# A change to a kernel

A Trainium2 kernel in raw Bass. Each change is traced through the code before it is run; then its result is given, and at the end why.

## The inputs

From the reference program:

~~~python
kernel_name = 'mk_conv_preact_d2_conv_nchw256_f65ef7'
~~~

The reference program's inputs, by name, type and shape:

~~~text
x: float32 [2, 256, 64, 64]
L0_conv_qkv_w: float32 [768, 256]
L0_conv_height_rel: float32 [127, 64]
L0_conv_width_rel: float32 [127, 64]
L1_conv_to_seq_w: float32 [256, 256]
L1_conv_to_seq_b: float32 [256]
L1_conv_in_proj_w: float32 [1024, 256]
L1_conv_conv_w: float32 [512, 4]
L1_conv_conv_b: float32 [512]
L1_conv_x_proj_w: float32 [48, 512]
L1_conv_dt_proj_w: float32 [512, 16]
L1_conv_dt_proj_b: float32 [512]
L1_conv_A_log: float32 [512, 16]
L1_conv_D: float32 [512]
L1_conv_out_proj_w: float32 [256, 512]
L1_conv_from_seq_w: float32 [256, 256]
L1_conv_from_seq_b: float32 [256]
~~~

## The kernel

This version passes the check below. Parts that the changes do not touch are left out, as marked.

~~~python
from contextlib import ExitStack
import concourse.bass as bass
from concourse import mybir
F32 = mybir.dt.float32
F32R = mybir.dt.float32r
ALU = mybir.AluOpType
ACT = mybir.ActivationFunctionType
AX = mybir.AxisListType
BATCH, C, HH, WW = 2, 256, 64, 64
L = HH * WW
P = 128
KT = C // P
EPS = 1e-5
HEADS, D = 4, 64
SCALE = float(D) ** -0.5
QB = 512
NB = L // QB
QT = QB // P
NKT = L // P
GK = 2
NG = NKT // GK
NCH = L // 512
REL = 2 * WW - 1
YQ = QB // WW
PREP_UNITS = 20
PREP_ACT, PREP_DVE, BLK_ACT = 28, 20, 3
DI, NS, DC, DR = 512, 16, 4, 16
DB = DI // P
T = 512
NC = L // T
GN_DVE = 25
def stand_apart(e, passed):
    e.sem_inc(passed, 1)
def group_norm(nc, role, e, gi, xn, loaded, s, t):
# ... lines 35 to 68 left out
GN_STATS, GN_ALL = 18, 2 * 25 - 4
def gn_stats(nc, e, b, xn, loaded, s, t):
    e.wait_ge(loaded, 16 * b + 16)
    for k in range(KT):
        for j in range(L // 512):
            nc.vector.bn_stats(t["st"][:, k, j, :], xn[:, k, j * 512:(j + 1) * 512]).then_inc(s["gn_dve"], 1)
    e.wait_ge(s["gn_dve"], b * GN_STATS + 16)
    for k in range(KT):
        nc.vector.bn_aggr(t["mv"][:, k, :], t["st"][:, k, :, :].rearrange("p a b -> p (a b)")).then_inc(s["gn_dve"], 1)
# ... lines 78 to 104 left out
def gn_tiles(sb, layer):
    return {"st": sb(layer + "_gn_stats", [P, KT, L // 512, 6]), "mv": sb(layer + "_gn_meanvar", [P, KT, 2]),
            "mg": sb(layer + "_gn_group", [P, KT, 2]), "df": sb(layer + "_gn_diff", [P, KT]), "sq": sb(layer + "_gn_square", [P, KT]),
            "va": sb(layer + "_gn_var", [P, KT]), "sd": sb(layer + "_gn_sd", [P, KT]), "rs": sb(layer + "_gn_rstd", [P, KT])}
def attention_layer(nc, x, x1, w_qk, w_v, height_rel, width_rel, key_hot, pos_hot, identity, group_mean):
    with ExitStack() as ctx:
        def sb(name, shape, dt=F32):
            return ctx.enter_context(nc.sbuf_tensor(name, shape, dt))
        def sem(name):
            return ctx.enter_context(nc.semaphore(name))
# ... lines 115 to 134 left out
        gavg = sb("a_gavg", [P, P])
        col_max = sb("a_col_max", [P, QT, HH])
        row_sum = sb("a_row_sum", [P, QT, HH])
        q_max = sb("a_q_max", [P, QT])
        r_less = sb("a_r_less", [P, QT, 3 * D])
        rh = sb("a_rh", [P, QT, 66])
        ones = sb("a_ones", [P, D])
        weighed = sb("a_weighed", [D, QB])
        rec = sb("a_rec", [P, QT])
        x_res = sb("a_x_res", [D, 2, QB])
        t = gn_tiles(sb, "a")
        t["gavg"] = gavg
        sc = ctx.enter_context(nc.psum_tensor("a_scores", [P, 2, GK, QB], F32))
        mx = ctx.enter_context(nc.psum_tensor("a_mx", [P, 2, 512], F32))
        oa = ctx.enter_context(nc.psum_tensor("a_oa", [P, QB], F32))
        mi = ctx.enter_context(nc.psum_tensor("a_mi", [P, 512], F32))
        t["gps"] = mi
        rh_ps = mx[:, 0, 0:QT * 66].rearrange("p (t r) -> p t r", t=QT)
        s = {n: sem("a_" + n) for n in ("gn_dve", "gn_pe", "gn_act")}
        const_in, x_in, wh_in = (sem("a_" + n) for n in ("const_in", "x_in", "wh_in"))
        res_in, x1_out = ([sem(f"a_{n}{k}") for k in range(2)] for n in ("res_in", "x1_out"))
        ones_set, hot_in = sem("a_ones_set"), sem("a_hot_in")
        passed = t["passed"] = sem("a_passed")
        proj_mm, prep_act, prep_dve, prep_pool = (sem("a_" + n) for n in ("proj_mm", "prep_act", "prep_dve", "prep_pool"))
        first_act, blk_act, rh_dve = (sem("a_" + n) for n in ("first_act", "blk_act", "rh_dve"))
        blk_pool, mx_mm, mx_red, rh_mm, sum_dve, max_dve, rp_dve, tr_mm, hi_act, lo_dve = (
            sem("a_" + n) for n in ("blk_pool", "mx_mm", "mx_red", "rh_mm", "sum_dve", "max_dve", "rp_dve", "tr_mm",
                                    "hi_act", "lo_dve"))
        score_mm, exp_act, lo_p, sum_pool, pv_mm, half_dve, oa_read, total_mm, rec_dve, spread_mm, norm_dve, out_pool = (
            sem("a_" + n) for n in ("score_mm", "exp_act", "lo_p", "sum_pool", "pv_mm", "half_dve", "oa_read", "total_mm",
                                    "rec_dve", "spread_mm", "norm_dve", "out_pool"))
        EXP0, LO0, SUM0 = 4, 2, 2
        def exp_count(B, g, which):
            return EXP0 + 2 * (B * NG + g) + which
        MAX_AT = {g: list(range(3 * (g - 1), min(3 * (g - 1) + 3, QT * NCH))) for g in range(1, 12)}
        N_CONST = 5
        def unit_bank(u):
            return sc[:, (u % 4) // 2, u % 2, :]
        def main_blocks(e, body):
            body(0, 0, 0, 2)
            body(0, 1, 1, 2)
            with e.Fori(1, NB // 2 - 1) as ii:
                body(ii, 0, 2, 2)
                body(ii, 1, 2, 2)
            body(NB // 2 - 1, 0, 2, 1)
            body(NB // 2 - 1, 1, 2, 0)
        block = ctx.enter_context(nc.Block())
        @block.sync
        def _(sp):
# ... lines 184 to 186 left out
            with sp.Fori(0, BATCH) as b:
                sp.wait_ge(proj_mm, b * (HEADS * PREP_UNITS))
                sp.dma_start(xn[:, :, :], x[bass.ds(b, 1), :, :].rearrange("o (k p) l -> (o p) k l", p=P)).then_inc(x_in, 16)
                with sp.Fori(0, HEADS) as h:
                    H = b * HEADS + h
                    sp.wait_ge(proj_mm, H * PREP_UNITS)
                    for k in range(KT):
                        for role in range(2):
                            sp.dma_start(w_head[:, k, 1 - role, :], w_qk[k * P:(k + 1) * P, bass.ds(h, 1), role, :]
                                         .rearrange("p o d -> p (o d)")).then_inc(wh_in, 16)
                    for i in range(NB):
                        sp.wait_ge(x1_out[i % 2], H * (8 * NB) + 16 * (i // 2))
                        sp.dma_start(x_res[:, i % 2, :], x[bass.ds(b, 1), bass.ds(h * D, D), i * QB:(i + 1) * QB]
                                     .rearrange("o c l -> (o c) l")).then_inc(res_in[i % 2], 16)
            for k in range(2):
                sp.wait_ge(x1_out[k], 8 * BATCH * HEADS * NB)
        @block.gpsimd
        def _(pool):
# ... lines 205 to 209 left out
            def q_low(H, i, sl, sums_done):
                B = H * NB + i
                pool.wait_ge(sum_pool, SUM0 + sums_done)
                pool.wait_ge(first_act, 3 * B + 2)
                stand_apart(pool, passed)
                nc.gpsimd.tensor_tensor(m_lo[0:D, sl, :], q_all[:, bass.ds(i * QB, QB)], m_hi[0:D, sl, :], ALU.subtract).then_inc(blk_pool, 1)
                pool.wait_ge(blk_pool, B + 1)
            with pool.Fori(0, BATCH) as b:
                with pool.Fori(0, HEADS) as h:
                    H = b * HEADS + h
# ... lines 220 to 224 left out
                    def finish(done, i, sl):
                        pool.wait_ge(norm_dve, done)
                        pool.wait_ge(res_in[sl], H * (8 * NB) + 8 * (i - sl) + 16)
                        stand_apart(pool, passed)
                        nc.gpsimd.tensor_tensor(x_res[:, sl, :], weighed[:, :], x_res[:, sl, :], ALU.add).then_inc(out_pool, 1)
                        pool.wait_ge(out_pool, done)
                        pool.dma_start(x1[bass.ds(b, 1), bass.ds(h * D, D), bass.ds(i * QB, QB)].rearrange("o c l -> (o c) l"),
                                       x_res[:, sl, :]).then_inc(x1_out[sl], 16)
                    def body(ii, sl, before, after):
                        i = 2 * ii + sl
                        B = H * NB + i
                        for g in range(1, NG):
                            pool.wait_ge(exp_act, exp_count(B, g, 1))
                            if g == 1:
                                if before:
                                    pool.wait_ge(total_mm, B - 1)
                                nc.gpsimd.tensor_tensor(p_sum[:, sl, :, :], probs[:, 0, :, :], probs[:, 1, :, :],
                                                        ALU.add).then_inc(sum_pool, 2)
                                if after:
                                    q_low(H, i + 1, 1 - sl, B * NG + 2)
                            else:
                                pool.wait_ge(sum_pool, SUM0 + B * NG + g)
                                nc.gpsimd.tensor_tensor(p_sum[:, sl, :, :], p_sum[:, sl, :, :], probs[:, g % 2, :, :],
                                                        ALU.add).then_inc(sum_pool, 1)
                            if g == 7 and before:
                                finish(B, i - 1, 1 - sl)
                        if not after:
                            finish(B + 1, i, sl)
                    main_blocks(pool, body)
        @block.scalar
        def _(act):
            act.sem_inc(exp_act, EXP0)
            def first_operands(H, i, sl):
                blk = bass.ds(i * QB, QB)
                act.wait_ge(rh_mm, H * NB + i)
                nc.scalar.activation(q_blk[:, :], q_all[:, blk], ACT.Copy).then_inc(first_act, 1)
                nc.scalar.activation(m_hi[0:D, sl, :], q_all[:, blk], ACT.Copy).then_inc(first_act, 1)
                nc.scalar.activation(m_hi[D:P, sl, :], w_all[D:P, blk], ACT.Copy).then_inc(first_act, 1)
            def other_operand(i, sl, n):
                blk = bass.ds(i * QB, QB)
                dst, src = ((m_lo[D:P, sl, :], q_all[:, blk]), (m_pos[0:D, sl, 0, :], w_all[0:D, blk]),
                            (m_pos[0:D, sl, 1, :], w_all[0:D, blk]))[n]
                nc.scalar.activation(dst, src, ACT.Copy).then_inc(blk_act, 1)
            with act.Fori(0, BATCH) as b:
                group_norm(nc, "scalar", act, b, xn, x_in, s, t)
                with act.Fori(0, HEADS) as h:
                    H = b * HEADS + h
                    for u in range(NCH):
                        act.wait_ge(proj_mm, H * PREP_UNITS + u + 1)
                        cols = slice(u * 512, (u + 1) * 512)
                        nc.scalar.activation(k_hl[0:D, cols], unit_bank(u)[0:D, :], ACT.Copy, scale=SCALE).then_inc(prep_act, 1)
                        nc.scalar.activation(q_all[:, cols], unit_bank(u)[D:P, :], ACT.Copy).then_inc(prep_act, 1)
                    for u in range(8, 16):
                        act.wait_ge(proj_mm, H * PREP_UNITS + u + 1)
                        nc.scalar.activation(w_all[D:P, :].rearrange("p (y x) -> p x y", x=WW)[:, 8 * (u - 8):8 * (u - 7), :],
                                             unit_bank(u)[D:P, :].rearrange("p (x y) -> p x y", x=8), ACT.Copy).then_inc(prep_act, 1)
                    act.wait_ge(prep_act, H * PREP_ACT + 24)
                    first_operands(H, 0, 0)
                    act.wait_ge(prep_dve, H * PREP_DVE + 16)
                    for n in range(3):
                        other_operand(0, 0, n)
                    for u in range(16, 20):
                        act.wait_ge(proj_mm, H * PREP_UNITS + u + 1)
                        nc.scalar.activation(v_hl[:, 8 * (u - 16):8 * (u - 15), 0:D],
                                             unit_bank(u).rearrange("p (t d) -> p t d", t=8), ACT.Copy).then_inc(prep_act, 1)
                    def r_hi(B, sl):
                        act.wait_ge(tr_mm, B + 1)
                        nc.scalar.activation(m_pos[D:P, sl, :, :], mx[D:P, :, :], ACT.Copy).then_inc(hi_act, 1)
                    first_operands(H, 1, 1)
                    r_hi(H * NB, 0)
                    def body(ii, sl, before, after):
                        i = 2 * ii + sl
                        B = H * NB + i
                        for g in range(NG):
                            act.wait_ge(score_mm, B * NG + g + 1)
                            act.wait_ge(lo_p, LO0 + B * NG + g - 1)
                            act.wait_ge(sum_pool, SUM0 + B * NG + g - 1)
                            nc.scalar.activation(probs[:, g % 2, :, :], sc[:, g % 2, :, :], ACT.Exp).then_inc(exp_act, 1)
                            nc.scalar.activation(p_hi[:, g % 4, :, :], sc[:, g % 2, :, :], ACT.Exp).then_inc(exp_act, 1)
                            if after and 1 <= g <= 3:
                                other_operand(i + 1, 1 - sl, g - 1)
                            if after and g == 13:
                                r_hi(B + 1, 1 - sl)
                            if after == 2 and g == NG - 1:
                                first_operands(H, i + 2, sl)
                    main_blocks(act, body)
        @block.vector
        def _(dve):
            dve.sem_inc(lo_p, LO0)
            with dve.Fori(0, BATCH) as b:
                group_norm(nc, "vector", dve, b, xn, x_in, s, t)
                with dve.Fori(0, HEADS) as h:
                    H = b * HEADS + h
                    for u in range(NCH):
                        dve.wait_ge(prep_act, H * PREP_ACT + 2 * u + 1)
                        cols = slice(u * 512, (u + 1) * 512)
                        nc.vector.scalar_tensor_tensor(out=k_hl[D:P, cols], in0=unit_bank(u)[0:D, :], scalar=SCALE,
                                                       in1=k_hl[0:D, cols], op0=ALU.mult, op1=ALU.subtract).then_inc(prep_dve, 1)
                    for u in range(8, 16):
                        dve.wait_ge(prep_act, H * PREP_ACT + 8 + u + 1)
                        hi, lo = (w_all[r, :].rearrange("p (y x) -> p x y", x=WW)[:, 8 * (u - 8):8 * (u - 7), :]
                                  for r in (slice(D, P), slice(0, D)))
                        nc.vector.tensor_tensor(lo, unit_bank(u)[D:P, :].rearrange("p (x y) -> p x y", x=8), hi,
                                                ALU.subtract).then_inc(prep_dve, 1)
                    def height_copy(B):
                        dve.wait_ge(rh_mm, B + 1)
                        nc.vector.tensor_copy(rh[:, :, 0:HH + 1], rh_ps[:, :, 0:HH + 1]).then_inc(rh_dve, 1)
                    def column_max(B, ks):
                        for k in ks:
                            qt, c = divmod(k, NCH)
                            dve.wait_ge(mx_mm, B * (QT * NCH) + k + 1)
                            nc.vector.tensor_reduce(col_max[:, qt, c * 8:(c + 1) * 8],
                                                    mx[:, k % 2, :].rearrange("p (y x) -> p y x", x=WW), AX.X, ALU.max).then_inc(mx_red, 1)
                    def less_max(B):
                        dve.wait_ge(rh_dve, B + 1)
                        dve.wait_ge(mx_red, B * (QT * NCH) + QT * NCH)
                        for half in range(2):
                            r = slice(half * D, half * D + D)
                            nc.vector.tensor_tensor(row_sum[r, :, :], rh[r, :, 1 - half:1 - half + HH], col_max[r, :, :], ALU.add).then_inc(sum_dve, 1)
                        dve.wait_ge(sum_dve, 2 * B + 2)
                        nc.vector.tensor_reduce(q_max[:, :], row_sum[:, :, :], AX.X, ALU.max).then_inc(max_dve, 1)
                        dve.wait_ge(max_dve, B + 1)
                        for half in range(2):
                            r = slice(half * D, half * D + D)
                            for kh in range(2):
                                c0 = 1 - half + kh * 32
                                nc.vector.tensor_tensor(r_less[r, :, D + kh * D:2 * D + kh * D].rearrange("p t (a y) -> p t a y", a=2),
                                                        rh[r, :, c0:c0 + 32].unsqueeze(2).to_broadcast([D, QT, 2, 32]),
                                                        q_max[r, :].unsqueeze(2).unsqueeze(3).to_broadcast([D, QT, 2, 32]),
                                                        ALU.subtract).then_inc(rp_dve, 1)
                    def r_lo(B, sl):
                        dve.wait_ge(hi_act, B + 1)
                        nc.vector.tensor_tensor(m_pos[96:P, sl, :, :], mx[96:P, :, :], m_pos[96:P, sl, :, :], ALU.subtract).then_inc(lo_dve, 1)
                    def low_probs(B, g):
                        dve.wait_ge(exp_act, exp_count(B, g, 2))
                        nc.vector.tensor_tensor(p_lo[:, g % 4, :, :], probs[:, g % 2, :, :], p_hi[:, g % 4, :, :],
                                                ALU.subtract).then_inc(lo_p, 1)
                    def take_weighed(done):
                        dve.wait_ge(pv_mm, done * NG)
                        dve.wait_ge(out_pool, done - 1)
                        nc.vector.tensor_copy(weighed[:, :], oa[D:P, :]).then_inc(half_dve, 1)
                        dve.wait_ge(half_dve, done)
                        nc.vector.tensor_tensor(weighed[:, :], oa[0:D, :], weighed[:, :], ALU.add).then_inc(oa_read, 1)
                    def invert_totals(done):
                        dve.wait_ge(total_mm, done)
                        nc.vector.reciprocal(rec[:, :], mi[:, 0:QT]).then_inc(rec_dve, 1)
                    def normalise(done):
                        dve.wait_ge(spread_mm, done)
                        dve.wait_ge(oa_read, done)
                        nc.vector.tensor_tensor(weighed[:, :], weighed[:, :], mi[0:D, :], ALU.mult).then_inc(norm_dve, 1)
                    height_copy(H * NB)
                    for u in range(16, 20):
                        column_max(H * NB, range((u - 16) * NCH, (u - 15) * NCH))
                        dve.wait_ge(prep_act, H * PREP_ACT + 8 + u + 1)
                        v8 = v_hl[:, 8 * (u - 16):8 * (u - 15), :]
                        nc.vector.tensor_tensor(v8[:, :, D:P], unit_bank(u).rearrange("p (t d) -> p t d", t=8), v8[:, :, 0:D],
                                                ALU.subtract).then_inc(prep_dve, 1)
                    less_max(H * NB)
                    r_lo(H * NB, 0)
                    def body(ii, sl, before, after):
                        i = 2 * ii + sl
                        B = H * NB + i
                        for g in range(NG):
                            if after and g == 1:
                                height_copy(B + 1)
                            if after:
                                column_max(B + 1, MAX_AT.get(g, []))
                            if after and g == 12:
                                less_max(B + 1)
                            if g >= 1:
                                low_probs(B, g - 1)
                            elif before:
                                low_probs(B - 1, NG - 1)
                            if before and g == 1:
                                take_weighed(B)
                            if before and g == 3:
                                invert_totals(B)
                            if before and g == 5:
                                normalise(B)
                            if after and g == 14:
                                r_lo(B + 1, 1 - sl)
                        if not after:
                            low_probs(B, NG - 1)
                            take_weighed(B + 1)
                            invert_totals(B + 1)
                            normalise(B + 1)
                    main_blocks(dve, body)
        @block.tensor
        def _(pe):
            pe.wait_ge(const_in, 16 * N_CONST)
            pe.wait_ge(hot_in, 32)
            pe.wait_ge(ones_set, 2)
            with pe.Fori(0, BATCH) as b:
                group_norm(nc, "tensor", pe, b, xn, x_in, s, t)
                pe.wait_ge(s["gn_dve"], b * GN_DVE + GN_DVE)
                stand_apart(pe, passed)
                with pe.Fori(0, HEADS) as h:
                    H = b * HEADS + h
                    pe.wait_ge(wh_in, H * 64 + 64)
                    pe.wait_ge(exp_act, exp_count(H * NB, -1, 2))
                    def bank_free(u):
                        if u >= 4:
                            if u < 12:
                                pe.wait_ge(prep_act, H * PREP_ACT + 2 * (u - 4) + 2)
                            pe.wait_ge(prep_dve, H * PREP_DVE + u - 4 + 1)
                    for u in range(NCH):
                        bank_free(u)
                        for k in range(KT):
                            mm = nc.tensor.matmul(unit_bank(u), w_head[:, k, :, :].rearrange("p a d -> p (a d)"),
# ... lines 434 to 436 left out
                    for u in range(8, 16):
                        bank_free(u)
                        stand_apart(pe, passed)
                        for j in range(8):
                            xq = (u - 8) * 8 + j
                            mm = nc.tensor.matmul(unit_bank(u)[D:P, j * HH:(j + 1) * HH], wrel[:, WW - 1 - xq:2 * WW - 1 - xq],
                                                  q_all[:, :].rearrange("p (y x) -> p x y", x=WW)[:, xq, :], start=True, stop=True)
                        mm.then_inc(proj_mm, 1)
                    def value_tile(u, j):
                        tok = slice(((u - 16) * 8 + j) * P, ((u - 16) * 8 + j + 1) * P)
                        for k in range(KT):
                            mm = nc.tensor.matmul(unit_bank(u)[:, j * D:(j + 1) * D], xn[:, k, tok],
                                                  w_val[:, k, bass.ds(h * D, D)], start=(k == 0), stop=(k == KT - 1))
                        if j == 7:
                            mm.then_inc(proj_mm, 1)
                    def height_logits(B, i):
                        pe.wait_ge(first_act, 3 * B + 1)
                        pe.wait_ge(lo_dve, B)
                        for qt in range(QT):
                            win = hrel[:, bass.ds(WW - 2 - 2 * qt - i * YQ, HH + 1)]
                            mm = nc.tensor.matmul(rh_ps[:, qt, 0:HH + 1], q_blk[:, qt * P:(qt + 1) * P], win, start=True, stop=True)
                        mm.then_inc(rh_mm, 1)
                    def max_scores(B, sl, k):
                        qt, c = divmod(k, NCH)
                        if k == 0:
                            pe.wait_ge(first_act, 3 * B + 3)
                            pe.wait_ge(rh_dve, B + 1)
                        elif k >= 2:
                            pe.wait_ge(mx_red, B * (QT * NCH) + k - 1)
                        nc.tensor.matmul(mx[:, k % 2, :], m_hi[:, sl, qt * P:(qt + 1) * P], k_pos[:, c * 512:(c + 1) * 512],
                                         start=True, stop=True).then_inc(mx_mm, 1)
                    def turn(B):
                        pe.wait_ge(rp_dve, 4 * B + 4)
                        for half in range(2):
                            for qt in range(QT):
                                mm = nc.tensor.transpose(mx[:, half, qt * P:(qt + 1) * P], r_less[:, qt, half * D:half * D + P], ident[:, :])
                        mm.then_inc(tr_mm, 1)
                    def scores(B, g, j, sl):
                        kt = g * GK + j
                        keys = slice(kt * P, (kt + 1) * P)
                        half, kp = divmod(kt, NKT // 2)
                        if j == 0:
                            pe.wait_ge(exp_act, exp_count(B, g - 2, 2))
                        nc.tensor.matmul(sc[:, g % 2, j, :], k_pos[:, keys], m_hi[:, sl, :], start=True, stop=False)
                        nc.tensor.matmul(sc[:, g % 2, j, :], k_hl[:, keys], m_lo[:, sl, :], start=False, stop=False)
                        mm = nc.tensor.matmul(sc[:, g % 2, j, :], pos[:, kp * P:(kp + 1) * P], m_pos[:, sl, half, :],
                                              start=False, stop=True)
                        if j == GK - 1:
                            mm.then_inc(score_mm, 1)
                    def weigh(B, g, part):
                        if part == 0:
                            pe.wait_ge(exp_act, exp_count(B, g, 2))
                            if g == 0:
                                pe.wait_ge(oa_read, B)
                        else:
                            pe.wait_ge(lo_p, LO0 + B * NG + g + 1)
                        for j in range(GK):
                            kt = g * GK + j
                            mm = nc.tensor.matmul(oa[:, :], v_hl[:, kt, :], (p_hi, p_lo)[part][:, g % 4, j, :],
                                                  start=(kt == 0 and part == 0), stop=(kt == NKT - 1 and part == 1))
                        if part == 1:
                            mm.then_inc(pv_mm, 1)
                    def totals(done, sl):
                        pe.wait_ge(sum_pool, SUM0 + done * NG)
                        pe.wait_ge(norm_dve, done - 1)
                        for qt in range(QT):
                            for j in range(GK):
                                mm = nc.tensor.matmul(mi[:, qt:qt + 1], p_sum[:, sl, j, qt * P:(qt + 1) * P], ones[:, 0:1],
                                                      start=(j == 0), stop=(j == GK - 1))
                        mm.then_inc(total_mm, 1)
                    def spread(done):
                        pe.wait_ge(rec_dve, done)
                        for qt in range(QT):
                            mm = nc.tensor.matmul(mi[0:D, qt * P:(qt + 1) * P], rec[:, qt:qt + 1].to_broadcast([P, D]), ident[:, :],
                                                  start=True, stop=True)
                        mm.then_inc(spread_mm, 1)
                    height_logits(H * NB, 0)
                    pe.wait_ge(prep_pool, H * NCH + NCH)
                    for u in range(16, 20):
                        bank_free(u)
                        for j in range(8):
                            max_scores(H * NB, 0, (u - 16) * NCH + j)
                            value_tile(u, j)
                    turn(H * NB)
                    pe.wait_ge(prep_dve, H * PREP_DVE + PREP_DVE)
                    stand_apart(pe, passed)
                    def body(ii, sl, before, after):
                        i = 2 * ii + sl
                        B = H * NB + i
                        pe.wait_ge(lo_dve, B + 1)
                        pe.wait_ge(blk_act, B * BLK_ACT + BLK_ACT)
                        pe.wait_ge(blk_pool, B + 1)
                        stand_apart(pe, passed)
                        for g in range(NG):
                            ks = list(MAX_AT.get(g, [])) if after else []
                            def one_max():
                                if ks:
                                    max_scores(B + 1, 1 - sl, ks.pop(0))
                            back = (B, g - 2) if g >= 2 else (B - 1, NG - 2 + g) if before else None
                            scores(B, g, 0, sl)
                            one_max()
                            scores(B, g, 1, sl)
                            if after and g == 0:
                                height_logits(B + 1, i + 1)
                            if back:
                                weigh(*back, 0)
                            one_max()
                            if back:
                                weigh(*back, 1)
                            one_max()
                            if before and g == 2:
                                totals(B, 1 - sl)
                            if before and g == 4:
                                spread(B)
                            if after and g == 13:
                                turn(B + 1)
                        if not after:
                            for g in (NG - 2, NG - 1):
                                weigh(B, g, 0)
                                weigh(B, g, 1)
                            totals(B + 1, sl)
                            spread(B + 1)
                    main_blocks(pe, body)
def mamba_layer(nc, x1, out, w_to, b_to, w_in, conv_w, conv_b, w_x, w_dt, b_dt, a_log, d_skip, w_out, w_from, b_from,
                identity, group_mean, pick):
    with ExitStack() as ctx:
        def sb(name, shape, dt=F32):
            return ctx.enter_context(nc.sbuf_tensor(name, shape, dt))
        def sem(name):
            return ctx.enter_context(nc.semaphore(name))
# ... lines 567 to 582 left out
        RING = 4
# ... lines 584 to 597 left out
        yp = ctx.enter_context(nc.psum_tensor("m_yp", [P, DB, T], F32))
        wk = ctx.enter_context(nc.psum_tensor("m_wk", [P, 4, T], F32))
        s = {n: sem("m_" + n) for n in ("gn_dve", "gn_pe", "gn_act")}
        passed = sem("m_passed")
# ... lines 602 to 612 left out
        NCHUNK = BATCH * NC
        FRONT = {1: ["SEQ0", "SEQ1"], 4: ["U0", "U1"], 5: ["U2", "U3"], 6: ["Z0", "Z1"], 7: ["Z2", "Z3"], 10: ["XD"],
                 11: ["DT0", "DT1", "DT2", "DT3"]}
        POST = {2: ["OUT0", "OUT1"], 3: ["FROM0", "FROM1"]}
        def order(front, post, states, first_bc):
            units = []
            for n in range(NS):
                if states and n + 1 < NS + (1 if front else 0):
                    units += [f"B{(n + 1) % NS}", f"C{(n + 1) % NS}"]
                units += (FRONT.get(n, []) if front else []) + (POST.get(n, []) if post else [])
            return units + (["B0", "C0"] if first_bc else [])
        ORDER = {"pro": order(True, False, False, True), "first": order(True, False, True, False),
                 "mid": order(True, True, True, False), "last": order(False, True, True, False),
                 "epi": order(False, True, False, False)}
        def act_reads(name):
            return name[:2] != "SE" and name[:2] != "FR"
        def dve_reads(name):
            return name[:2] in ("SE", "FR", "XD")
        class Place:
            def __init__(self, kind, CH):
                self.kind, self.CH = kind, CH
            def before(self, reads):
                def n(kind):
                    return sum(reads(x) for x in ORDER[kind])
                if self.kind == "pro":
                    return 0
                if self.kind == "first":
                    return n("pro")
                if self.kind == "epi":
                    return n("pro") + n("first") + (NCHUNK - 2) * n("mid") + n("last")
                return n("pro") + n("first") + (self.CH - 1) * n("mid")
            def upto(self, name, reads):
                units = ORDER[self.kind]
                return self.before(reads) + sum(reads(x) for x in units[:units.index(name) + 1])
            def mm(self, name):
                return self.upto(name, lambda x: True)
            def act(self, name):
                return self.upto(name, act_reads)
            def dve(self, name):
                return self.upto(name, dve_reads)
            def bank(self, name):
                return wk[:, ORDER[self.kind].index(name) % 4, :]
        def at_least(e, sem_, value):
            if isinstance(value, int) and value <= 0:
                return
            e.wait_ge(sem_, value)
        def chunks(e, body):
            last = NC // 2 - 1
            for b in range(BATCH):
                for q in range(2):
                    body("first" if b == 0 and q == 0 else "mid", b, q, b * NC + q, q)
                with e.Fori(1, last) as cc:
                    for q in range(2):
                        body("mid", b, 2 * cc + q, 2 * cc + (b * NC + q), q)
                for q in range(2):
                    c = 2 * last + q
                    body("last" if b == BATCH - 1 and q == 1 else "mid", b, c, b * NC + c, q)
        def chunk_of(tensor, b, c, off):
            if isinstance(c, int):
                b, c = divmod(b * NC + c + off, NC)
                return tensor[b, :, c * T:(c + 1) * T].rearrange("(k p) l -> p k l", p=P)
            return tensor[b, :, bass.ds((c + off) * T, T)].rearrange("(k p) l -> p k l", p=P)
# ... lines 675 to 678 left out
        def _(sp):
            sp.dma_start(xn_all, x1[0, :, :].rearrange("(k p) l -> p k l", p=P)).then_inc(all_in, 16)
            for dst, src in consts:
                sp.dma_start(dst[tuple(slice(None) for _ in dst.shape)], src).then_inc(const_in, 16)
            sp.dma_start(s_dt[4 * NS:5 * NS, :], w_dt).then_inc(const_in, 16)
            sp.dma_start(x_in_t[:, :, :], chunk_of(x1, 0, 0, 0)).then_inc(xc_in, 16)
# ... lines 685 to 690 left out
            def body(kind, b, c, CH, q):
                at = Place(kind, CH)
                if kind != "last" and not (isinstance(CH, int) and CH + 2 >= NCHUNK):
                    sp.wait_ge(wk_mm, at.mm("SEQ1"))
                    sp.dma_start(x_in_t[:, :, :], chunk_of(x1, b, c, 2)).then_inc(xc_in, 16)
                if kind != "first":
                    sp.wait_ge(wk_dve, at.dve("FROM1"))
                    sp.dma_start(chunk_of(out, b, c, -1), x_res[:, :, :]).then_inc(out_out, 16)
                    sp.wait_ge(out_out, CH * 16)
                    sp.dma_start(x_res[:, :, :], chunk_of(x1, b, c, 0)).then_inc(res_in, 16)
# ... lines 701 to 707 left out
            def low_part(CH):
                pool.wait_ge(one_dve, CH + 1)
                nc.gpsimd.tensor_tensor(low_e[:, :, :], low_e[:, :, :], e_abs[:, :, :], ALU.subtract).then_inc(low_pool, 1)
            def gate(CH, q):
                pool.wait_ge(yd_dve, (CH + 1) * DB)
                nc.gpsimd.tensor_tensor(y[:, :, :], y[:, :, :], z_act[:, q, :, :], ALU.mult).then_inc(y_pool, 1)
            low_part(0)
            def body(kind, b, c, CH, q):
                at = Place(kind, CH)
                pool.wait_ge(du_dve, CH + 1)
                for n in range(NS):
                    if n == 0:
                        b_ready = Place("pro", 0).act("B0") if kind == "first" else at.before(act_reads) - 1
                    else:
                        b_ready = at.act(f"B{n}")
                    pool.wait_ge(wk_act, b_ready)
                    at_least(pool, y_mm, CH * NS + n - (RING - 1))
                    nc.gpsimd.tensor_tensor(ring[:, n % RING, :, :], du[:, :, :],
                                            bc_all[:, n % 2, 0:1, :].to_broadcast([P, DB, T]), ALU.mult).then_inc(dbu, 1)
                    if n == 1 and kind != "first":
                        gate(CH - 1, 1 - q)
                    if n == 13 and kind != "last":
                        low_part(CH + 1)
# ... lines 731 to 769 left out
            def copy_row(at, n, k, CH):
                name = f"{'BC'[k]}{n % NS}"
                act.wait_ge(wk_mm, at.mm(name))
                at_least(act, (dbu, hc_done)[k], CH * NS + n - 1)
                nc.scalar.activation(bc_all[:, n % 2, k, :], at.bank(name), ACT.Copy).then_inc(wk_act, 1)
# ... lines 775 to 779 left out
            def body(kind, b, c, CH, q):
                at = Place(kind, CH)
                act.wait_ge(delta_dve, CH + 1)
                act.wait_ge(a_dve, 1)
                for n in range(NS):
                    at_least(act, scan, CH * (NS * DB) + (n - 1) * DB)
                    for k in range(DB):
                        nc.scalar.activation(d_a[:, n % 2, k, :], delta[:, k, :], ACT.Exp, scale=a_neg[:, k, n:n + 1]).then_inc(da_act, 1)
                    if n + 1 < NS or kind != "last":
                        for k in range(2):
                            copy_row(at, n + 1, k, CH)
                    if kind != "last":
                        front(at, n, CH + 1, 1 - q)
                    if kind != "first":
                        post(at, n)
            def post(at, n):
                if n == 2:
                    for k in range(KT):
                        act.wait_ge(wk_mm, at.mm(f"OUT{k}"))
                        nc.scalar.activation(o_in[:, k, :], at.bank(f"OUT{k}"), ACT.Copy).then_inc(wk_act, 1)
# ... lines 800 to 802 left out
        def _(dve):
            dve.wait_ge(a_act, 1)
            nc.vector.tensor_scalar(a_neg[:, :, :], a_exp[:, :, :], -1.0, None, ALU.mult).then_inc(a_dve, 1)
            for b in range(BATCH):
                gn_stats(nc, dve, b, xn_all, all_in, s, tiles[b])
# ... lines 808 to 811 left out
            def front(at, n, CH, q, b):
# ... lines 813 to 817 left out
                if n == 1:
                    for k in range(KT):
                        dve.wait_ge(wk_mm, at.mm(f"SEQ{k}"))
                        nc.vector.tensor_scalar(seq[:, k, :], at.bank(f"SEQ{k}"), s_bto[:, k:k + 1], None, ALU.add).then_inc(wk_dve, 1)
                if 5 <= n < 5 + DB:
                    k = n - 5
# ... lines 824 to 850 left out
            def seam(CH, q):
                at_least(dve, da_act, CH * (NS * DB))
                at_least(dve, dbu, CH * NS)
                dve.wait_ge(sum_dve, CH + 1)
                dve.wait_ge(v_act, (CH + 1) * DB)
                nc.vector.tensor_tensor(delta[:, :, :], relu_v[:, :, :], log_e[:, :, :], ALU.add).then_inc(delta_dve, 1)
                dve.wait_ge(delta_dve, CH + 1)
                nc.vector.tensor_tensor(du[:, :, :], delta[:, :, :], u_act[:, q, :, :], ALU.mult).then_inc(du_dve, 1)
            def skip(CH, q):
                dve.wait_ge(y_mm, (CH + 1) * NS)
                for k in range(DB):
                    nc.vector.scalar_tensor_tensor(out=y[:, k, :], in0=u_act[:, q, k, :], scalar=s_d[:, k:k + 1],
                                                   in1=yp[:, k, :], op0=ALU.mult, op1=ALU.add).then_inc(yd_dve, 1)
            def residual(at, CH):
                dve.wait_ge(res_in, 16 * CH + 16)
                for k in range(KT):
                    dve.wait_ge(wk_mm, at.mm(f"FROM{k}"))
                    nc.vector.scalar_tensor_tensor(out=x_res[:, k, :], in0=at.bank(f"FROM{k}"), scalar=s_bfrom[:, k:k + 1],
                                                   in1=x_res[:, k, :], op0=ALU.add, op1=ALU.add).then_inc(wk_dve, 1)
# ... lines 870 to 872 left out
            def body(kind, b, c, CH, q):
                at = Place(kind, CH)
                if isinstance(CH, int) and CH % NC == 0 and CH > 0:
                    dve.wait_ge(st_dve, CH * NS)
                    nc.vector.memset(state[:, :, :], 0.0).then_inc(state0, 1)
                for n in range(NS):
                    r = n % RING
                    dve.wait_ge(dbu, CH * NS + n + 1)
                    if n == 0:
                        at_least(dve, st_dve, CH * NS)
                        dve.wait_ge(state0, b + 1)
                    for k in range(DB):
                        dve.wait_ge(da_act, CH * (NS * DB) + n * DB + k + 1)
                        nc.vector.tensor_tensor_scan(ring[:, r, k, :], d_a[:, n % 2, k, :], ring[:, r, k, :],
                                                     state[:, k, n:n + 1], ALU.mult, ALU.add).then_inc(scan, 1)
                    dve.wait_ge(scan, CH * (NS * DB) + (n + 1) * DB)
                    nc.vector.tensor_copy(state[:, :, n], ring[:, r, :, T - 1]).then_inc(st_dve, 1)
                    if n == 0 and kind != "first":
                        skip(CH - 1, 1 - q)
                    if kind != "last":
                        front(at, n, CH + 1, 1 - q, (b + 1 if c == NC - 1 else b) if isinstance(c, int) else b)
                    dve.wait_ge(st_dve, CH * NS + n + 1)
                    if n == 0:
                        c_ready = Place("pro", 0).act("C0") if kind == "first" else at.before(act_reads)
                    else:
                        c_ready = at.act(f"C{n}")
                    dve.wait_ge(wk_act, c_ready)
                    nc.vector.tensor_tensor(ring[:, r, :, :], ring[:, r, :, :],
                                            bc_all[:, n % 2, 1:2, :].to_broadcast([P, DB, T]), ALU.mult).then_inc(hc_done, 1)
                    if n == 3 and kind != "first":
                        residual(at, CH - 1)
                if kind != "last":
                    seam(CH + 1, 1 - q)
# ... lines 906 to 909 left out
        def _(pe):
# ... lines 911 to 914 left out
            pe.wait_ge(s["gn_dve"], GN_ALL)
            def bank_free(at, name):
                units = ORDER[at.kind]
                i = units.index(name)
                if i < 4:
                    at_least(pe, wk_act, at.before(act_reads))
                    at_least(pe, wk_dve, at.before(dve_reads))
                elif dve_reads(units[i - 4]):
                    pe.wait_ge(wk_dve, at.dve(units[i - 4]))
                else:
                    pe.wait_ge(wk_act, at.act(units[i - 4]))
            def project(at, name, w, m, src, k_tiles):
                bank_free(at, name)
                for k in range(k_tiles):
                    mm = nc.tensor.matmul(at.bank(name), w[:, k, m * P:(m + 1) * P], src(k), start=(k == 0), stop=(k == k_tiles - 1))
                mm.then_inc(wk_mm, 1)
# ... lines 931 to 955 left out
            def post(at, n, CH):
                if n == 2:
                    pe.wait_ge(y_pool, CH + 1)
                    for m in range(KT):
                        project(at, f"OUT{m}", s_out, m, lambda k: y[:, k, :], DB)
                if n == 3:
                    pe.wait_ge(wk_act, at.act("OUT1"))
                    for m in range(KT):
                        project(at, f"FROM{m}", s_from, m, lambda k: o_in[:, k, :], KT)
            def copy_rows(at, n, q):
                for k in range(2):
                    name = f"{'BC'[k]}{n % NS}"
                    bank_free(at, name)
                    nc.tensor.matmul(at.bank(name), s_pick[:, k * NS + n % NS, :], bc[:, q, :], start=True, stop=True).then_inc(wk_mm, 1)
# ... lines 970 to 974 left out
            def body(kind, b, c, CH, q):
                at = Place(kind, CH)
                def add_up(n):
                    pe.wait_ge(hc_done, CH * NS + n + 1)
                    if n == 0:
                        at_least(pe, yd_dve, CH * DB)
                    for k in range(DB):
                        mm = nc.tensor.matmul(yp[:, k, :], ident[:, :], ring[:, n % RING, k, :], start=(n == 0), stop=(n == NS - 1))
                    mm.then_inc(y_mm, 1)
                for n in range(NS):
                    if n + 1 < NS:
                        copy_rows(at, n + 1, q)
                    elif kind != "last":
                        pe.wait_ge(wk_dve, at.dve("XD"))
                        copy_rows(at, n + 1, 1 - q)
                    if kind != "last":
                        front(at, n, CH + 1, 1 - q)
                    if kind != "first":
                        post(at, n, CH - 1)
                    if n >= 1:
                        add_up(n - 1)
                add_up(NS - 1)
# ... lines 997 to 999 left out
ATT_IN = ["w_qk", "w_v", "height_rel", "width_rel", "key_hot", "pos_hot", "identity", "group_mean"]
MAM_IN = ["w_to", "b_to", "w_in", "conv_w", "conv_b", "w_x", "w_dt", "b_dt", "a_log", "d_skip", "w_out", "w_from", "b_from",
# ... lines 1002 to 1010 left out
    def rows(v):
        return np.ascontiguousarray(np.swapaxes(v.reshape(v.shape[0] // P, P, *v.shape[1:]), 0, 1))
# ... lines 1013 to 1041 left out
def kernel(**inputs):
# ... lines 1043 to 1047 left out
    dram = {n: nc.dram_tensor(n, v.shape, mybir.dt.from_np(v.dtype), kind="ExternalInput").ap() for n, v in arrays.items()}
    x1 = nc.dram_tensor("x1", [BATCH, C, L], F32).ap()
    out = nc.dram_tensor("out", [BATCH, C, L], F32, kind="ExternalOutput").ap()
# ... lines 1051 to 1055 left out
~~~

## The check

Each version is built for the chip and then run in the instruction-level simulator with its race detector on. The run must end, and the outputs must be finite and agree with the reference within bounds. A version can fail by a data race, a semaphore race, a deadlock, NaN or inf, wrong values, a read of memory that it has not written, or a refusal by the build. The simulator fills memory that was never written with NaN and refuses most reads of bytes that still belong to an earlier tile. The race detector takes semaphore waits and drains, with what follows from them, as order. Queue order serves between TensorE's matmuls and transposes, except in the row-tile case below; on another engine it does not order a compute instruction's write after an earlier compute instruction's read, whatever the distance. It also counts as data races, when nothing orders them, two engines on one PSUM bank and 32-partition quadrant, reads included; two matmuls from different row tiles of one tiling mode into one bank and quadrant; and two Pool instructions in which different Q7 cores both read or both write the same 16 partitions, the cores being counted from each operand's start partition. A wait on an engine's compute instruction covers its earlier compute instructions. Most reads of SBUF or PSUM bytes last written under another tensor's name are refused, padding included.

## Change 1, to the kernel above

~~~diff
--- before.py
+++ after.py
@@ -166,7 +166,10 @@
         EXP0, LO0, SUM0 = 4, 2, 2
         def exp_count(B, g, which):
             return EXP0 + 2 * (B * NG + g) + which
-        MAX_AT = {g: list(range(3 * (g - 1), min(3 * (g - 1) + 3, QT * NCH))) for g in range(1, 12)}
+        MAX_COUNT = (0,2,2,2,3,3,3,3,3,3,3,3,2,0,0,0)
+        MAX_AT = [range(sum(MAX_COUNT[:g]), sum(MAX_COUNT[:g + 1])) for g in range(NG)]
+        LAST_WEIGHED = ((NG - 3, NG - 2), (NG - 1,), ())
+        HEIGHT_AT, HEIGHT_COPY_AT, LESS_AT, TURN_AT, R_HI_AT, R_LO_AT, TAKE_AT = 0, 1, 13, 14, 14, 15, 2
         N_CONST = 5
         def unit_bank(u):
             return sc[:, (u % 4) // 2, u % 2, :]
@@ -283,15 +286,19 @@
                     act.wait_ge(prep_dve, H * PREP_DVE + 16)
                     for n in range(3):
                         other_operand(0, 0, n)
-                    for u in range(16, 20):
+                    def value_hi(u):
                         act.wait_ge(proj_mm, H * PREP_UNITS + u + 1)
                         nc.scalar.activation(v_hl[:, 8 * (u - 16):8 * (u - 15), 0:D],
                                              unit_bank(u).rearrange("p (t d) -> p t d", t=8), ACT.Copy).then_inc(prep_act, 1)
                     def r_hi(B, sl):
                         act.wait_ge(tr_mm, B + 1)
                         nc.scalar.activation(m_pos[D:P, sl, :, :], mx[D:P, :, :], ACT.Copy).then_inc(hi_act, 1)
+                    value_hi(16)
+                    value_hi(17)
                     first_operands(H, 1, 1)
+                    value_hi(18)
                     r_hi(H * NB, 0)
+                    value_hi(19)
                     def body(ii, sl, before, after):
                         i = 2 * ii + sl
                         B = H * NB + i
@@ -303,7 +310,7 @@
                             nc.scalar.activation(p_hi[:, g % 4, :, :], sc[:, g % 2, :, :], ACT.Exp).then_inc(exp_act, 1)
                             if after and 1 <= g <= 3:
                                 other_operand(i + 1, 1 - sl, g - 1)
-                            if after and g == 13:
+                            if after and g == R_HI_AT:
                                 r_hi(B + 1, 1 - sl)
                             if after == 2 and g == NG - 1:
                                 first_operands(H, i + 2, sl)
@@ -373,36 +380,41 @@
                         dve.wait_ge(oa_read, done)
                         nc.vector.tensor_tensor(weighed[:, :], weighed[:, :], mi[0:D, :], ALU.mult).then_inc(norm_dve, 1)
                     height_copy(H * NB)
-                    for u in range(16, 20):
-                        column_max(H * NB, range((u - 16) * NCH, (u - 15) * NCH))
+                    def value_lo(u):
                         dve.wait_ge(prep_act, H * PREP_ACT + 8 + u + 1)
                         v8 = v_hl[:, 8 * (u - 16):8 * (u - 15), :]
                         nc.vector.tensor_tensor(v8[:, :, D:P], unit_bank(u).rearrange("p (t d) -> p t d", t=8), v8[:, :, 0:D],
                                                 ALU.subtract).then_inc(prep_dve, 1)
+                    column_max(H * NB, range(16))
+                    value_lo(16)
+                    column_max(H * NB, range(16, 32))
                     less_max(H * NB)
+                    value_lo(17)
+                    value_lo(18)
                     r_lo(H * NB, 0)
+                    value_lo(19)
                     def body(ii, sl, before, after):
                         i = 2 * ii + sl
                         B = H * NB + i
                         for g in range(NG):
-                            if after and g == 1:
+                            if before and g == TAKE_AT:
+                                take_weighed(B)
+                            if after and g == HEIGHT_COPY_AT:
                                 height_copy(B + 1)
                             if after:
-                                column_max(B + 1, MAX_AT.get(g, []))
-                            if after and g == 12:
-                                less_max(B + 1)
+                                column_max(B + 1, MAX_AT[g])
+                            if after and g == R_LO_AT:
+                                r_lo(B + 1, 1 - sl)
                             if g >= 1:
                                 low_probs(B, g - 1)
                             elif before:
                                 low_probs(B - 1, NG - 1)
-                            if before and g == 1:
-                                take_weighed(B)
+                            if after and g == LESS_AT:
+                                less_max(B + 1)
                             if before and g == 3:
                                 invert_totals(B)
                             if before and g == 5:
                                 normalise(B)
-                            if after and g == 14:
-                                r_lo(B + 1, 1 - sl)
                         if not after:
                             low_probs(B, NG - 1)
                             take_weighed(B + 1)
@@ -512,14 +524,19 @@
                         mm.then_inc(spread_mm, 1)
                     height_logits(H * NB, 0)
                     pe.wait_ge(prep_pool, H * NCH + NCH)
-                    for u in range(16, 20):
+                    for u in (16, 17):
                         bank_free(u)
                         for j in range(8):
-                            max_scores(H * NB, 0, (u - 16) * NCH + j)
+                            for k in range(2):
+                                max_scores(H * NB, 0, 2 * (8 * (u - 16) + j) + k)
                             value_tile(u, j)
+                    bank_free(18)
+                    for j in range(8):
+                        value_tile(18, j)
                     turn(H * NB)
-                    pe.wait_ge(prep_dve, H * PREP_DVE + PREP_DVE)
-                    stand_apart(pe, passed)
+                    bank_free(19)
+                    for j in range(8):
+                        value_tile(19, j)
                     def body(ii, sl, before, after):
                         i = 2 * ii + sl
                         B = H * NB + i
@@ -528,30 +545,32 @@
                         pe.wait_ge(blk_pool, B + 1)
                         stand_apart(pe, passed)
                         for g in range(NG):
-                            ks = list(MAX_AT.get(g, [])) if after else []
+                            ks = list(MAX_AT[g]) if after else []
                             def one_max():
                                 if ks:
                                     max_scores(B + 1, 1 - sl, ks.pop(0))
-                            back = (B, g - 2) if g >= 2 else (B - 1, NG - 2 + g) if before else None
+                            if not before and g == 1:
+                                pe.wait_ge(prep_dve, H * PREP_DVE + PREP_DVE)
+                                stand_apart(pe, passed)
+                            back = [(B, g - 3)] if g >= 3 else [(B - 1, n) for n in LAST_WEIGHED[g]] if before else []
                             scores(B, g, 0, sl)
                             one_max()
                             scores(B, g, 1, sl)
-                            if after and g == 0:
+                            if after and g == HEIGHT_AT:
                                 height_logits(B + 1, i + 1)
-                            if back:
-                                weigh(*back, 0)
-                            one_max()
-                            if back:
-                                weigh(*back, 1)
+                            for part in range(2):
+                                for group in back:
+                                    weigh(*group, part)
+                                one_max()
                             one_max()
                             if before and g == 2:
                                 totals(B, 1 - sl)
                             if before and g == 4:
                                 spread(B)
-                            if after and g == 13:
+                            if after and g == TURN_AT:
                                 turn(B + 1)
                         if not after:
-                            for g in (NG - 2, NG - 1):
+                            for g in (NG - 3, NG - 2, NG - 1):
                                 weigh(B, g, 0)
                                 weigh(B, g, 1)
                             totals(B + 1, sl)
~~~

### Trace

1. Hunks.
 - Constants: MAX_AT becomes a list built from MAX_COUNT; LAST_WEIGHED and positions for height logits, height copy, less_max, turn, r_hi, r_lo and take_weighed are named.
 - ACT prep: value_hi(16), (17), first_operands(H,1,1), value_hi(18), r_hi, value_hi(19). This touches v_hl, sc banks, q_blk, m_hi, m_pos, mx, prep_act, first_act, hi_act.
 - ACT body: r_hi at g=14.
 - DVE prep: 16 column maxima, value_lo(16), 16 more, less_max, value_lo(17), (18), r_lo, value_lo(19).
 - DVE body: take_weighed at g=2, r_lo at 15 before low_probs, less_max at 13 after low_probs.
 - PE prep: 32 max_scores inside units 16 and 17, unit 18, turn, unit 19; the wait on prep_dve leaves.
 - PE body: that wait at g=1 of the first block; weigh lags three groups; turn at 14.

2. Counts. MAX_COUNT has 16 entries, NG = 32/2 = 16. The sum is 2+2+2 + 8*3 + 2 = 32 = QT*NCH. The PE body calls one_max four times per g (after scores j=0, after each part, once more), and no entry exceeds 3, so each list is emptied. In prep, k = 2*(8*(u-16)+j)+{0,1} runs 0 to 31 in order.

3. Does prep deadlock? PE k=2 needs mx_red >= 32B+1, which DVE gives after mx_mm 1. value_lo(16) needs prep_act 28H+25, which value_hi(16) supplies on proj_mm 20H+17. PE issues unit 16's last tile right after k=14 and 15; those need mx_red 13 and 14, inside DVE's first sixteen. bank_free(17), (18), (19) need prep_dve 14, 15, 16, all supplied by the earlier units 8 to 15. turn waits rp_dve 4B+4 from less_max, which needs only the maxima and rh_dve. ACT reaches r_hi after value_hi(18) (proj_mm 19, before turn). value_hi(19) needs unit 19, issued after turn. DVE's value_lo(17), (18) need prep_act 26 and 27, both before r_hi on ACT. The chain moves in one direction.

4. May first_operands(H,1,1) overwrite q_blk while unit 16 is still near? It waits `act.wait_ge(rh_mm, H * NB + i)` with i=1, so block 0's height matmuls, the readers of q_blk, are complete. The m_hi slot 1 readers belong to the previous head; ACT has already waited on proj_mm of this head, a later TensorE instruction.

5. Does block 0's score at g=0 hit a bank still being read? Units 16 and 17 occupy sc[:,0,0] and sc[:,0,1], exactly the g=0 destinations, and the prep_dve wait is no longer ahead of them. The body begins with `pe.wait_ge(lo_dve, B + 1)`. r_lo comes after value_lo(16), (17), (18) on DVE, and a wait covers earlier instructions there. Each value_lo waited for its value_hi through prep_act, so ACT's reads are also behind it. The g=1 banks hold units 18 and 19; `pe.wait_ge(prep_dve, H * PREP_DVE + PREP_DVE)` precedes scores(B,1). That wait also stands ahead of the first weigh of this head (g=3), so v_hl is complete.

6. The ring p_hi[g%4] now has less slack. exp at g overwrites g-4. It waits score_mm for scores(B,g), and PE issues weigh(B,g-4) in trip g-1, ahead of scores(B,g). For g=4: weigh(B,0) is in trip 3, before scores 4. Wrap: slot 0 at g=0 held group 12, weighed in trip 15. g=1 overwrites 13, weighed in trip 0. g=2 overwrites 14, also trip 0. g=3 overwrites 15, trip 1. Exactly enough each time. The Trainium skill's page "TensorE: Matmul & The Clock Gate" says matmuls start and complete in program order, so score_mm implies these reads. low_probs writes p_lo[g%4] after exp_act of g, itself after that same score_mm, so part 1 reads are covered too.

7. Does every group get weighed once and within its accumulation? Trips 3 to 15 weigh 0 to 12; the next block does 13 and 14 in trip 0, 15 in trip 1; the final block does 13 to 15 in the tail. start is set only at kt=0 part 0 and stop at kt=31 part 1. pv_mm rises 16 per block. Trip 0 runs both part 0s and then both part 1s; addition order alone changes.

8. oa handover. take_weighed(B) at DVE g=2 waits pv_mm 16B, reached in PE trip 1. weigh(B-1,15,1) there needs lo_p 2+16B, given by DVE at g=0. Meanwhile trip 1's k=0 needs rh_dve B+2 from DVE's g=1 height_copy, which needs PE trip 0's height_logits. DVE's g=1 column maxima 0 and 1 need PE's k=0, 1, with k=1 ahead of part 1. No cycle. PE's `pe.wait_ge(oa_read, B)` comes at trip 3, after DVE's g=2 take, so no bank clash in oa.

9. Middle and late trips. At g=4, k=6,7,8: k=8 needs mx_red of k=6, reduced at DVE g=4 before low_probs(B,3). DVE reaches g=4 after low_probs(B,2), for which scores 2 suffice. less_max at g=13 follows low_probs(B,12) and all 32 reductions. PE turn at trip 14 follows scores 14 and waits rp_dve; ACT's r_hi after exp 14 waits tr_mm; exp 14 needs lo_p 2+16B+13, that is low_probs(B,12), done. DVE r_lo at 15 waits hi_act, then low_probs(B,14). Exp 15 needs low_probs(B,13), which DVE ran at g=14. Nothing earlier waits for r_lo.

10. mx reuse: turn writes both mx banks after rp_dve, which covers every column_max. The next height_logits waits `pe.wait_ge(lo_dve, B)` for its own B, so r_lo, and through hi_act r_hi, have finished reading. k=1 goes into the second bank behind that same wait.

11. DVE write-after-read on its own queue: by the check's description, its queue alone does not order a compute instruction's write after an earlier compute instruction's read. col_max readers are covered by the sum_dve wait in less_max. q_max and rh readers are covered when r_lo waits hi_act, whose chain runs tr_mm, then rp_dve; r_lo still follows less_max in prep and body. weighed is protected by out_pool and half_dve as their lines state.

12. Operands keep their shapes, partitions and engines; no allocation grows. The left-out pieces (among them three projection lines of PE, group_norm, Pool's key setup) are not altered by the diff.

13. Weighing: the riskiest new access is scores(B,0) over units 16 and 17 without the full prep_dve wait; `pe.wait_ge(lo_dve, B + 1)` closes it because r_lo sits after value_lo(18). Next is the p_hi ring at zero slack, closed by score_mm. The forecast is that the version passes.

Verdict before the run: it passes the check (chance of passing: 92 in 100).

### Result

The version passed the check.

## Why change 1 passed

A near version deadlocked:

~~~text
DeadlockException: Deadlock detected!
simulate(): machine quiescent with 10 timeline(s) still parked — deadlock:
  Core 0: DVE waits for PE, PE waits for DVE.
  The program has branches, so an instruction said to be still to come may never run.
  Core 0: DVE is stuck at I-2740 (TensorReduce, kernel.py:343): a_mx_mm (Sem121) is 63 and must be >= 64. PE I-4375 (Matmult, kernel.py:478) adds 1 on each pass of its loop, and PE is stuck in that loop at I-4984; 186 more instructions would add to it.
[cut]
~~~

From that version to this one:

~~~diff
--- before.py
+++ after.py
@@ -167,8 +167,8 @@
         def exp_count(B, g, which):
             return EXP0 + 2 * (B * NG + g) + which
-        MAX_COUNT = (0,2,2,3,3,3,3,3,3,3,3,4,0,0,0,0)
+        MAX_COUNT = (0,2,2,2,3,3,3,3,3,3,3,3,2,0,0,0)
         MAX_AT = [range(sum(MAX_COUNT[:g]), sum(MAX_COUNT[:g + 1])) for g in range(NG)]
         LAST_WEIGHED = ((NG - 3, NG - 2), (NG - 1,), ())
-        HEIGHT_AT, HEIGHT_COPY_AT, LESS_AT, TURN_AT, R_HI_AT, R_LO_AT, TAKE_AT = 0, 1, 12, 14, 14, 15, 1
+        HEIGHT_AT, HEIGHT_COPY_AT, LESS_AT, TURN_AT, R_HI_AT, R_LO_AT, TAKE_AT = 0, 1, 13, 14, 14, 15, 2
         N_CONST = 5
         def unit_bank(u):
@@ -398,4 +398,6 @@
                         B = H * NB + i
                         for g in range(NG):
+                            if before and g == TAKE_AT:
+                                take_weighed(B)
                             if after and g == HEIGHT_COPY_AT:
                                 height_copy(B + 1)
@@ -408,6 +410,4 @@
                             elif before:
                                 low_probs(B - 1, NG - 1)
-                            if before and g == TAKE_AT:
-                                take_weighed(B)
                             if after and g == LESS_AT:
                                 less_max(B + 1)
@@ -563,4 +563,5 @@
                                     weigh(*group, part)
                                 one_max()
+                            one_max()
                             if before and g == 2:
                                 totals(B, 1 - sl)
~~~

`less_max` and the next block's `turn` both depend on all 32 `max_scores`, and PE builds `ks` afresh in each trip, so a maximum left in it at the end of a trip is never issued. The easiest place to break is the match between `MAX_COUNT` and the `one_max()` calls in a trip. Here a trip has four calls: after `scores(B, g, 0, sl)`, twice inside `for part in range(2)`, and once after that loop. The largest entry is 3, and the entries sum to 32. Each `ks` list is emptied, and the spare call does nothing because of `if ks:`.

The near version had an entry of 4 at g=11 but only three calls, since the `one_max()` after the part loop was absent. Its counts before g=11 sum to 28, so k=28 to 30 were issued and k=31 stayed in `ks`. For block 1, `mx_mm` then stops at 32+31 = 63, while `column_max` waits for 32+31+1 = 64, the two numbers in the message. PE then waits for DVE, likely in `weigh` on `lo_p`, because DVE stopped before `low_probs(B, 10)`; the message does not name that wait. The rule comes from the code: a semaphore target needs as many issued increments.

Of the lines that differ, the new `MAX_COUNT` alone or the added `one_max()` alone would empty the lists (neither was run alone); the changed positions and the moved `take_weighed` issue no `max_scores`.

On a chip. No chip run of this version is shown, and a pass in the simulator leaves that open.

The trace in hindsight. The forecast was right. Step 2 decided it: the sum of 32 and the number of `one_max()` calls set against the entries are what the near version's 63 against 64 turns on.

Step 6 has one false remark: "Exactly enough each time." That holds for g=4 to 15 and, at the wrap, for g=0 and g=1. For g=2 the old group 14 is weighed in trip 0, and for g=3 group 15 in trip 1, so each leaves one whole trip spare. The ordering conclusion stands.

The pass agrees with steps 5, 8 and 9 on the removed `prep_dve` wait, the `oa` handover and the late trips. Step 12 rested on left-out lines being untouched by the diff.

To carry over. When a schedule table deals out instructions that one engine issues through a fixed number of calls per trip and another engine counts by semaphore, compare every entry with the number of calls, as well as the table's sum with the total.
